# Extending the one-hot table lookup in the first chunk from five tiles to six, with the DMA-turned tiles starting one later

A Trainium2 kernel in raw Bass, reviewed for correctness before it was run.

## The reference

~~~python
import numpy as np
import jax
import jax.numpy as jnp
def _softmax(x, axis=-1):
    return jax.nn.softmax(x, axis=axis)
def _gelu(x):
    return jax.nn.gelu(x, approximate=True)
def _silu(x):
    return jax.nn.silu(x)
def _sigmoid(x):
    return jax.nn.sigmoid(x)
def _layernorm(x, axis=-1, eps=1e-05):
    m = jnp.mean(x, axis=axis, keepdims=True)
    v = jnp.var(x, axis=axis, keepdims=True)
    return (x - m) / jnp.sqrt(v + eps)
def _scatter_add(tgt, idx, src, axis=0):
    return tgt.at[idx].add(src)
def _segment_sum(src, seg, n):
    return jax.ops.segment_sum(src, seg, n)
kernel_name = 'mk_dlrm_tower_d1_rec_r8_b513ad'
def setup_inputs(seed: int=0):
    np.random.seed(seed)
    _w = jnp.asarray
    def _rec_inputs():
        import jax
        import jax.numpy as jnp
        _tk = jax.random.key(seed)
        dense_ctx = jax.random.normal(jax.random.fold_in(_tk, 190), (2048, 16), jnp.float32)
        ids = jnp.stack([jax.random.randint(jax.random.fold_in(_tk, 200 + f), (2048,), 0, v, jnp.int32) for f, v in enumerate([125000, 125000, 125000, 1000, 1000, 1250, 1250, 12500, 1250, 12500, 1250, 1250, 1250, 1250, 1000, 1000, 12500, 12500, 12500, 1000, 1250, 1250, 12500, 1250, 1250, 1000, 12500, 1250, 1250, 1000, 1000, 1000, 1000, 1000, 1250, 1250, 1000, 1000, 1250, 1000])], axis=1)
        tbl_0 = 0.05 * jax.random.normal(jax.random.fold_in(_tk, 500 + 0), (125000, 64), jnp.float32)
        tbl_1 = 0.05 * jax.random.normal(jax.random.fold_in(_tk, 500 + 1), (125000, 64), jnp.float32)
        tbl_2 = 0.05 * jax.random.normal(jax.random.fold_in(_tk, 500 + 2), (125000, 64), jnp.float32)
        tbl_3 = 0.05 * jax.random.normal(jax.random.fold_in(_tk, 500 + 3), (1000, 64), jnp.float32)
        tbl_4 = 0.05 * jax.random.normal(jax.random.fold_in(_tk, 500 + 4), (1000, 64), jnp.float32)
        tbl_5 = 0.05 * jax.random.normal(jax.random.fold_in(_tk, 500 + 5), (1250, 64), jnp.float32)
        tbl_6 = 0.05 * jax.random.normal(jax.random.fold_in(_tk, 500 + 6), (1250, 64), jnp.float32)
        tbl_7 = 0.05 * jax.random.normal(jax.random.fold_in(_tk, 500 + 7), (12500, 64), jnp.float32)
        tbl_8 = 0.05 * jax.random.normal(jax.random.fold_in(_tk, 500 + 8), (1250, 64), jnp.float32)
        tbl_9 = 0.05 * jax.random.normal(jax.random.fold_in(_tk, 500 + 9), (12500, 64), jnp.float32)
        tbl_10 = 0.05 * jax.random.normal(jax.random.fold_in(_tk, 500 + 10), (1250, 64), jnp.float32)
        tbl_11 = 0.05 * jax.random.normal(jax.random.fold_in(_tk, 500 + 11), (1250, 64), jnp.float32)
        tbl_12 = 0.05 * jax.random.normal(jax.random.fold_in(_tk, 500 + 12), (1250, 64), jnp.float32)
        tbl_13 = 0.05 * jax.random.normal(jax.random.fold_in(_tk, 500 + 13), (1250, 64), jnp.float32)
        tbl_14 = 0.05 * jax.random.normal(jax.random.fold_in(_tk, 500 + 14), (1000, 64), jnp.float32)
        tbl_15 = 0.05 * jax.random.normal(jax.random.fold_in(_tk, 500 + 15), (1000, 64), jnp.float32)
        tbl_16 = 0.05 * jax.random.normal(jax.random.fold_in(_tk, 500 + 16), (12500, 64), jnp.float32)
        tbl_17 = 0.05 * jax.random.normal(jax.random.fold_in(_tk, 500 + 17), (12500, 64), jnp.float32)
        tbl_18 = 0.05 * jax.random.normal(jax.random.fold_in(_tk, 500 + 18), (12500, 64), jnp.float32)
        tbl_19 = 0.05 * jax.random.normal(jax.random.fold_in(_tk, 500 + 19), (1000, 64), jnp.float32)
        tbl_20 = 0.05 * jax.random.normal(jax.random.fold_in(_tk, 500 + 20), (1250, 64), jnp.float32)
        tbl_21 = 0.05 * jax.random.normal(jax.random.fold_in(_tk, 500 + 21), (1250, 64), jnp.float32)
        tbl_22 = 0.05 * jax.random.normal(jax.random.fold_in(_tk, 500 + 22), (12500, 64), jnp.float32)
        tbl_23 = 0.05 * jax.random.normal(jax.random.fold_in(_tk, 500 + 23), (1250, 64), jnp.float32)
        tbl_24 = 0.05 * jax.random.normal(jax.random.fold_in(_tk, 500 + 24), (1250, 64), jnp.float32)
        tbl_25 = 0.05 * jax.random.normal(jax.random.fold_in(_tk, 500 + 25), (1000, 64), jnp.float32)
        tbl_26 = 0.05 * jax.random.normal(jax.random.fold_in(_tk, 500 + 26), (12500, 64), jnp.float32)
        tbl_27 = 0.05 * jax.random.normal(jax.random.fold_in(_tk, 500 + 27), (1250, 64), jnp.float32)
        tbl_28 = 0.05 * jax.random.normal(jax.random.fold_in(_tk, 500 + 28), (1250, 64), jnp.float32)
        tbl_29 = 0.05 * jax.random.normal(jax.random.fold_in(_tk, 500 + 29), (1000, 64), jnp.float32)
        tbl_30 = 0.05 * jax.random.normal(jax.random.fold_in(_tk, 500 + 30), (1000, 64), jnp.float32)
        tbl_31 = 0.05 * jax.random.normal(jax.random.fold_in(_tk, 500 + 31), (1000, 64), jnp.float32)
        tbl_32 = 0.05 * jax.random.normal(jax.random.fold_in(_tk, 500 + 32), (1000, 64), jnp.float32)
        tbl_33 = 0.05 * jax.random.normal(jax.random.fold_in(_tk, 500 + 33), (1000, 64), jnp.float32)
        tbl_34 = 0.05 * jax.random.normal(jax.random.fold_in(_tk, 500 + 34), (1250, 64), jnp.float32)
        tbl_35 = 0.05 * jax.random.normal(jax.random.fold_in(_tk, 500 + 35), (1250, 64), jnp.float32)
        tbl_36 = 0.05 * jax.random.normal(jax.random.fold_in(_tk, 500 + 36), (1000, 64), jnp.float32)
        tbl_37 = 0.05 * jax.random.normal(jax.random.fold_in(_tk, 500 + 37), (1000, 64), jnp.float32)
        tbl_38 = 0.05 * jax.random.normal(jax.random.fold_in(_tk, 500 + 38), (1250, 64), jnp.float32)
        tbl_39 = 0.05 * jax.random.normal(jax.random.fold_in(_tk, 500 + 39), (1000, 64), jnp.float32)
        _rk = jax.random.fold_in(_tk, 7)
        W_top1 = 0.0354441 * jax.random.normal(jax.random.fold_in(_tk, 801), (796, 512), jnp.float32)
        W_top2 = 0.0441942 * jax.random.normal(jax.random.fold_in(_tk, 802), (512, 256), jnp.float32)
        W_top3 = 0.0625 * jax.random.normal(jax.random.fold_in(_tk, 803), (256, 1), jnp.float32)
        b_top1 = jnp.zeros((512,), jnp.float32)
        b_top2 = jnp.zeros((256,), jnp.float32)
        return (dense_ctx, ids, tbl_0, tbl_1, tbl_2, tbl_3, tbl_4, tbl_5, tbl_6, tbl_7, tbl_8, tbl_9, tbl_10, tbl_11, tbl_12, tbl_13, tbl_14, tbl_15, tbl_16, tbl_17, tbl_18, tbl_19, tbl_20, tbl_21, tbl_22, tbl_23, tbl_24, tbl_25, tbl_26, tbl_27, tbl_28, tbl_29, tbl_30, tbl_31, tbl_32, tbl_33, tbl_34, tbl_35, tbl_36, tbl_37, tbl_38, tbl_39, W_top1, b_top1, W_top2, b_top2, W_top3)
    dense_ctx, ids, tbl_0, tbl_1, tbl_2, tbl_3, tbl_4, tbl_5, tbl_6, tbl_7, tbl_8, tbl_9, tbl_10, tbl_11, tbl_12, tbl_13, tbl_14, tbl_15, tbl_16, tbl_17, tbl_18, tbl_19, tbl_20, tbl_21, tbl_22, tbl_23, tbl_24, tbl_25, tbl_26, tbl_27, tbl_28, tbl_29, tbl_30, tbl_31, tbl_32, tbl_33, tbl_34, tbl_35, tbl_36, tbl_37, tbl_38, tbl_39, W_top1, b_top1, W_top2, b_top2, W_top3 = _rec_inputs()
    def _L0_rec_setup():
        import jax, jax.numpy as jnp
        import numpy as np
        B, N, E = (1024, 40, 64)
        P = N * (N - 1) // 2
        def _pair_indices(n):
            row, col = ([], [])
            for i in range(n - 1):
                for j in range(i + 1, n):
                    row.append(i)
                    col.append(j)
            return (np.asarray(row), np.asarray(col))
        key = jax.random.key(seed)
        k1, k2 = jax.random.split(key)
        inputs = jax.random.normal(k1, (B, N, E), dtype=jnp.float32)
        std = float(np.sqrt(2.0 / (E + E)))
        param = jax.random.normal(k2, (E, P, E), dtype=jnp.float32) * std
        return {'inputs': inputs, 'param': param}
    _L0_rec_all = _L0_rec_setup()
    _L0_rec_in = {k: v for k, v in _L0_rec_all.items() if k in ('param',)}
    del _L0_rec_all
    return {'dense_ctx': dense_ctx, 'ids': ids, 'tbl_0': tbl_0, 'tbl_1': tbl_1, 'tbl_2': tbl_2, 'tbl_3': tbl_3, 'tbl_4': tbl_4, 'tbl_5': tbl_5, 'tbl_6': tbl_6, 'tbl_7': tbl_7, 'tbl_8': tbl_8, 'tbl_9': tbl_9, 'tbl_10': tbl_10, 'tbl_11': tbl_11, 'tbl_12': tbl_12, 'tbl_13': tbl_13, 'tbl_14': tbl_14, 'tbl_15': tbl_15, 'tbl_16': tbl_16, 'tbl_17': tbl_17, 'tbl_18': tbl_18, 'tbl_19': tbl_19, 'tbl_20': tbl_20, 'tbl_21': tbl_21, 'tbl_22': tbl_22, 'tbl_23': tbl_23, 'tbl_24': tbl_24, 'tbl_25': tbl_25, 'tbl_26': tbl_26, 'tbl_27': tbl_27, 'tbl_28': tbl_28, 'tbl_29': tbl_29, 'tbl_30': tbl_30, 'tbl_31': tbl_31, 'tbl_32': tbl_32, 'tbl_33': tbl_33, 'tbl_34': tbl_34, 'tbl_35': tbl_35, 'tbl_36': tbl_36, 'tbl_37': tbl_37, 'tbl_38': tbl_38, 'tbl_39': tbl_39, 'W_top1': W_top1, 'b_top1': b_top1, 'W_top2': W_top2, 'b_top2': b_top2, 'W_top3': W_top3, 'L0_rec_param': _L0_rec_in['param']}
def reference(dense_ctx, ids, tbl_0, tbl_1, tbl_2, tbl_3, tbl_4, tbl_5, tbl_6, tbl_7, tbl_8, tbl_9, tbl_10, tbl_11, tbl_12, tbl_13, tbl_14, tbl_15, tbl_16, tbl_17, tbl_18, tbl_19, tbl_20, tbl_21, tbl_22, tbl_23, tbl_24, tbl_25, tbl_26, tbl_27, tbl_28, tbl_29, tbl_30, tbl_31, tbl_32, tbl_33, tbl_34, tbl_35, tbl_36, tbl_37, tbl_38, tbl_39, W_top1, b_top1, W_top2, b_top2, W_top3, L0_rec_param):
    import jax
    import jax.numpy as jnp
    def _L0_rec_ref(inputs, param):
        import jax, jax.numpy as jnp
        import numpy as np
        B, N, E = (1024, 40, 64)
        P = N * (N - 1) // 2
        def _pair_indices(n):
            row, col = ([], [])
            for i in range(n - 1):
                for j in range(i + 1, n):
                    row.append(i)
                    col.append(j)
            return (np.asarray(row), np.asarray(col))
        n = inputs.shape[1]
        rowidx, colidx = _pair_indices(n)
        p = inputs[:, rowidx]
        q = inputs[:, colidx]
        out = jnp.einsum('bie,fie,bif->bi', p, param, q)
        return out[:, None, :]
    e = jnp.stack([tbl_0[ids[:, 0]], tbl_1[ids[:, 1]], tbl_2[ids[:, 2]], tbl_3[ids[:, 3]], tbl_4[ids[:, 4]], tbl_5[ids[:, 5]], tbl_6[ids[:, 6]], tbl_7[ids[:, 7]], tbl_8[ids[:, 8]], tbl_9[ids[:, 9]], tbl_10[ids[:, 10]], tbl_11[ids[:, 11]], tbl_12[ids[:, 12]], tbl_13[ids[:, 13]], tbl_14[ids[:, 14]], tbl_15[ids[:, 15]], tbl_16[ids[:, 16]], tbl_17[ids[:, 17]], tbl_18[ids[:, 18]], tbl_19[ids[:, 19]], tbl_20[ids[:, 20]], tbl_21[ids[:, 21]], tbl_22[ids[:, 22]], tbl_23[ids[:, 23]], tbl_24[ids[:, 24]], tbl_25[ids[:, 25]], tbl_26[ids[:, 26]], tbl_27[ids[:, 27]], tbl_28[ids[:, 28]], tbl_29[ids[:, 29]], tbl_30[ids[:, 30]], tbl_31[ids[:, 31]], tbl_32[ids[:, 32]], tbl_33[ids[:, 33]], tbl_34[ids[:, 34]], tbl_35[ids[:, 35]], tbl_36[ids[:, 36]], tbl_37[ids[:, 37]], tbl_38[ids[:, 38]], tbl_39[ids[:, 39]]], axis=1)
    z = _L0_rec_ref(e, L0_rec_param)
    z = z.reshape(z.shape[0], -1)
    h = jnp.concatenate([z, dense_ctx], axis=1)
    h = jnp.maximum(h @ W_top1 + b_top1, 0.0)
    h = jnp.maximum(h @ W_top2 + b_top2, 0.0)
    y = h @ W_top3
    return y
_drawn_inputs = setup_inputs
def setup_inputs(seed=0):
    import zlib
    import numpy as np
    out = dict(_drawn_inputs(seed))
    spreads = {'b_top1': (0.0, 0.1), 'b_top2': (0.0, 0.1)}
    factors = {}
    for name, (base, spread) in spreads.items():
        noise = np.random.default_rng([zlib.crc32(name.encode()), seed]).standard_normal(out[name].shape)
        drawn = base * np.exp(spread * noise) if base else spread * noise
        out[name] = jnp.asarray(drawn.astype(out[name].dtype))
    for name, factor in factors.items():
        out[name] = (out[name] * factor).astype(out[name].dtype)
    return out
~~~

## The kernel before

This version passed the check below.

Parts that the change does not touch are left out, as marked.

~~~python
from contextlib import ExitStack
import concourse.bass as bass
from concourse import mybir
F32 = mybir.dt.float32
I32 = mybir.dt.int32
U16 = mybir.dt.uint16
ALU = mybir.AluOpType
ACT = mybir.ActivationFunctionType
AX = mybir.AxisListType
P = 128
E = 64
FIELDS = 40
BATCH = 2048
DENSE = 16
H1, H2 = 512, 256
TILES = FIELDS // 2
NB = 512
CHUNKS = BATCH // NB
BT = NB // P
FIXED = 4
ONE_HOT = (4, 5, 6, 7, 8)
APART = [(m, k) for m in range(FIXED, TILES) for k in range(FIXED, m + m % 2)]
INSIDE = [(m, k) for m in range(FIXED) for k in range(m + m % 2)]
ACROSS = [(m, k) for m in ONE_HOT for k in range(FIXED)]
UNITS = APART + INSIDE + ACROSS
BLOCKS = [(u, jj) for u, (m, k) in enumerate(UNITS) for jj in ((0, 1) if k < m else (0,))]
BLOCKS_OF = [[b for b, (v, _) in enumerate(BLOCKS) if v == u] for u in range(len(UNITS))]
WIDES = [(m, t) for m in range(FIXED, TILES) for t in range(BT)]
NW = BT * (TILES - FIXED)
WIDE_PAIRS = 4 * FIXED
ALL_TILES = CHUNKS * TILES
IDX = FIELDS * BT
PIECE = 6
W_SLOTS = 6
G_SLOTS = 3
PLANE_SLOTS = 2
RING = 7
PROD_SLOTS = 12
WIDE_SLOTS = 4
REDUCE_LAG = 4
COLS = 4
SUMS = 2 * COLS
Z_FIRSTS = [[0, 8, 16, 24, 30, 38]] + [[0, 7, 13, 19, 25, 33]] * (CHUNKS - 1)
ZS = [len(first) - 1 for first in Z_FIRSTS]
PARTS = 2
ZT = 7
Z_SLOTS = ZT + 3
DENSE_TILE = (3, 3, 3, 3)
DENSE_PART = DENSE // COLS
DENSE_AT = [[32 * i + 2 * SUMS // COLS * (first[t + 1] - first[t]) for i in range(COLS)]
            for first, t in zip(Z_FIRSTS, DENSE_TILE)]
SMALL = (3, 4, 14, 15, 19, 25, 29, 30, 31, 32)
OTHERS = [f for f in range(FIELDS) if f not in SMALL]
FIELD_AT = OTHERS[:2 * ONE_HOT[0]] + list(SMALL) + OTHERS[2 * ONE_HOT[0]:]
HOT_P, HOT_J, HOT_SPLIT = 125, 8, 112
HOT_AT = {0: (4, 5), 2: (6,), 10: (7,), 21: (8,)}
FIRST_TILES = [4, 5, 0, 6, 1, 7, 2, 8, 3]
IDX_AFTER = 0
KH1, KH2 = H1 // P, H2 // P
STEPS = KH1 + KH2 + 1
FIRST_TURNED = 9
TURN_AHEAD = 16
TILE_AHEAD = [26, 32, 29, 7, 15, 6, 2, 7, 8, 6, 9, 10, 12, 11, 5, 7, 20, 2, 22, 25]
STEP_AT = [None, [17, 24, 42, 50, 62, 66, 87], [36, 55, 90, 105, 128, 141, 167], [36, 55, 91, 105, 128, 141, 167]]
TURN_LAG = 11
GROUP_LAG = ([7, 2, 8, 6, 7, 3, 5, 7, 5, 7, 4, 4, 4, 4, 5, 5, 9, 5, 5, 5, 6, 6, 5, 7, 6, 6, 6, 7, 8, 8, 7, 7, 7, 7, 7, 8, 6, 7], [7, 6, 5, 3, 7, 5, 5, 8, 7, 6, 6, 6, 4, 4, 4, 6, 6, 5, 4, 6, 6, 7, 8, 8, 7, 6, 6, 5, 5, 3, 3, 3, 7])
BEHIND_LAST = 8
VECTOR_SUMS = [None, [3, 2, 0, 2, 1, 2, 0], [2, 1, 2, 2, 1, 1, 2], [2, 3, 3, 2, 2, 1, 1]]
VECTOR_TOO = [None, [(20, 60, 4)], [], []]
BY_ROW = [0.2, 0.7, 0, 0]
def pair(i, j):
    return i * FIELDS - i * (i + 1) // 2 + j - i - 1
def order(c):
    units = [("unit", u) for u in range(len(UNITS))]
    wides = [("wide", v) for v in range(len(WIDES))]
    items = []
    if c == 0:
        for n in range(len(FIRST_TILES)):
            items += [item for item in units if set(reads(UNITS[item[1]])) <= set(FIRST_TILES[:n + 1]) and item not in items]
        rest = wides[BT * (ONE_HOT[-1] + 1 - FIXED):]
        late = [item for item in units[:len(APART)] if item not in items]
    else:
        rest = wides
        late = units[len(APART):len(APART) + len(INSIDE)] + units[:len(APART)]
    row_first = [sum(UNITS[u][0] < m for _, u in late) for m in range(TILES + 1)]
    at = 0
    for i, (_, v) in enumerate(rest):
        m, t = WIDES[v]
        evenly = (len(late) - BEHIND_LAST) * i / (len(rest) - 1)
        by_row = row_first[m] + (row_first[m + 1] - row_first[m]) * t / BT
        place = max(at, round(BY_ROW[c] * by_row + (1 - BY_ROW[c]) * evenly))
        items += late[at:place] + [("wide", v)]
        at = place
    return items + late[at:]
def reads(unit):
    m, k = unit
    return (m, k) if k < m else (m, m - 1)
ORDERS = [order(c) for c in range(CHUNKS)]
NI = len(ORDERS[0])
ITEMS = [(c, kind, i) for c in range(CHUNKS) for kind, i in ORDERS[c]]
ALL_ITEMS = len(ITEMS)
PLACE = {item: n for n, item in enumerate(ITEMS)}
UNIT_ORDER = [[i for kind, i in ORDERS[c] if kind == "unit"] for c in range(CHUNKS)]
WIDE_ORDER = [[i for kind, i in ORDERS[c] if kind == "wide"] for c in range(CHUNKS)]
U_NUMBER = {own: n for n, own in enumerate((c, u) for c in range(CHUNKS) for u in UNIT_ORDER[c])}
ALL_UNITS = list(U_NUMBER)
W_NUMBER = {own: n for n, own in enumerate((c, v) for c in range(CHUNKS) for v in WIDE_ORDER[c])}
ALL_WIDES = list(W_NUMBER)
BLOCK_ORDER = [[b for u in UNIT_ORDER[c] for b in BLOCKS_OF[u]] for c in range(CHUNKS)]
GROUPS_IN = [first[-1] for first in Z_FIRSTS]
GROUP_FIRSTS = [[min(SUMS * g, len(BLOCK_ORDER[c])) for g in range(GROUPS_IN[c] + 1)] for c in range(CHUNKS)]
ALL_GROUPS = [(c, g) for c in range(CHUNKS) for g in range(GROUPS_IN[c])]
GROUP_NUMBER = {own: n for n, own in enumerate(ALL_GROUPS)}
def row_of(item):
    _, kind, i = item
    return UNITS[i][0] if kind == "unit" else WIDES[i][0]
def part_of(v):
    m = WIDES[v][0]
    return (m - FIXED) * WIDE_PAIRS // P
FIRST_OF = {}
for _n, _item in enumerate(ITEMS):
    FIRST_OF.setdefault((_item[0], row_of(_item)), _n)
def weight_plan():
    columns, place, pieces, at = [], {}, [], {}
    for c in range(CHUNKS):
        first = True
        for kind, i in ORDERS[c]:
            m = row_of((c, kind, i))
            if kind == "wide" and (c, m) in at:
                place[c, kind, i] = at[c, m]
                pieces[at[c, m][0]][2] = PLACE[c, kind, i]
                continue
            size = 1 if kind == "unit" else FIXED
            if first or pieces[-1][1] + size > PIECE:
                if first and c > 2:
                    start = chunk_start
                elif c > 2:
                    start = pieces[-1][0] + pieces[-1][1]
                else:
                    start = len(columns)
                if first and c == 2:
                    chunk_start = start
                pieces.append([start, 0, 0])
                first = False
            piece = pieces[-1]
            place[c, kind, i] = len(pieces) - 1, piece[1]
            if kind == "wide":
                at[c, m] = place[c, kind, i]
            if c < 3:
                columns += [(m, UNITS[i][1])] if kind == "unit" else [(m, k) for k in range(FIXED)]
            piece[1] += size
            piece[2] = max(piece[2], PLACE[c, kind, i])
    return columns, place, pieces
COLUMNS, WEIGHT_PLACE, PIECES = weight_plan()
MLP_BEHIND = 2 * W_SLOTS
IDX_BEHIND = {c: 2 + W_SLOTS + min(WEIGHT_PLACE[c - 1, kind, i][0] for kind, i in ORDERS[c - 1]) for c in range(2, CHUNKS)}
W1_AGAIN = 1 + W_SLOTS + min(p for p, piece in enumerate(PIECES) if piece[2] >= NI + STEP_AT[1][KH1 - 1])
def through(n):
    return 2 * (n + 1)
# ... lines 160 to 179 left out
LAST_WIDE = {}
# ... lines 181 to 183 left out
ALL_TURNS = list(dict.fromkeys(sorted(LAST_WIDE, key=lambda own: PLACE[own[0], "wide", LAST_WIDE[own]])))
TURN_NUMBER = {own: n for n, own in enumerate(ALL_TURNS)}
# ... lines 186 to 188 left out
def by_vector_at_step(c, s):
    n = c * NI + STEP_AT[c][s]
    seen = [v for v in WIDE_ORDER[c] if PLACE[c, "wide", v] < n - 1]
    return seen[-VECTOR_SUMS[c][s]:] if VECTOR_SUMS[c][s] else []
BY_VECTOR = {}
for _c in range(1, CHUNKS):
# ... lines 195 to 197 left out
    for _i, _v in enumerate(WIDE_ORDER[_c]):
        if (_c, _v) not in BY_VECTOR and any(_a <= PLACE[_c, "wide", _v] - _c * NI < _b and _i % _k == 0 for _a, _b, _k in VECTOR_TOO[_c]):
            BY_VECTOR[_c, _v] = PLACE[_c, "wide", _v] + 2
BY_VECTOR = dict(sorted(BY_VECTOR.items(), key=lambda own: (own[1], PLACE[own[0][0], "wide", own[0][1]])))
BY_VECTOR_AT = {}
for _own, _n in BY_VECTOR.items():
    BY_VECTOR_AT.setdefault(_n, []).append(_own)
def fixed_slot(c):
    return c % 2 * FIXED
def slot_of(tile):
    c, m = divmod(tile, TILES)
    if m < FIXED:
        return fixed_slot(c) + m, c // 2 + 1
    n = c * (TILES - FIXED) + m - FIXED - len(ONE_HOT)
    return 2 * FIXED + n % G_SLOTS, n // G_SLOTS + 1
def stationary(item):
    _, kind, i = item
    m = row_of(item)
    if kind == "unit":
        return reads(UNITS[i])
    return (m,)
def tiles_of(item):
    _, kind, i = item
    return stationary(item) if kind == "unit" else [*range(FIXED), WIDES[i][0]]
def last_reader(c, m):
    return max(PLACE[c, kind, i] for kind, i in ORDERS[c] if m in stationary((c, kind, i)))
def by_dma(tile):
    return tile >= FIRST_TURNED
def prep_wanted(tile):
    c, m = divmod(tile, TILES)
    if c > 0:
        first = min(n for n, item in enumerate(ITEMS) if item[0] == c and max(tiles_of(item)) >= m)
        return max(first - TILE_AHEAD[m], last_reader(c - 1, m) + 5)
    first = min(n for n, item in enumerate(ITEMS[:NI]) if m in tiles_of(item))
    return first if not by_dma(tile) else first - 2 - 3 * (m - ONE_HOT[-1]) // 2
PREP_AT = {}
for _tile in reversed(range(ALL_TILES)):
    PREP_AT[_tile] = prep_wanted(_tile)
    if by_dma(_tile) and _tile + 1 < ALL_TILES:
        PREP_AT[_tile] = min(PREP_AT[_tile], PREP_AT[_tile + 1])
def prep_at(tile):
    return PREP_AT[tile]
TILE_ORDER = FIRST_TILES + list(range(len(FIRST_TILES), ALL_TILES))
T_NUMBER = {tile: n for n, tile in enumerate(TILE_ORDER)}
PE_NUMBER = {tile: n for n, tile in enumerate(t for t in TILE_ORDER if not by_dma(t))}
DMA_TILES = [tile for tile in TILE_ORDER if by_dma(tile)]
DMA_NUMBER = {tile: n for n, tile in enumerate(DMA_TILES)}
GATHERED = [tile for tile in range(ALL_TILES) if tile not in ONE_HOT]
TILES_AT = {}
for _t in TILE_ORDER:
    TILES_AT.setdefault(prep_at(_t), []).append(_t)
STEPS_AT = {(_c + 1) * NI + STEP_AT[_c + 1][_s]: (_c, _s) for _c in range(CHUNKS - 1) for _s in range(STEPS)}
TURNS_AT = {turn_at(_i): _i for _i in range(len(ALL_TURNS))}
Z_ORDER = [item for _, item in sorted(
    [(group_at(GROUP_NUMBER[c, Z_FIRSTS[c][t + 1] - 1]) + 0.5, (c, t)) for c in range(CHUNKS) for t in range(ZS[c])]
    + [(turn_at(i) if turn_at(i) < ALL_ITEMS else 2 * ALL_ITEMS + i, (c, ZT - PARTS + h)) for i, (c, h) in enumerate(ALL_TURNS)])]
Z_NUMBER = {item: n for n, item in enumerate(Z_ORDER)}
def z_all(c):
    return max(Z_NUMBER[c, t] for t in range(ZT)) + 1
def bank_plan():
    takers = []
    for n in range(ALL_ITEMS):
        takers += [("tile", t) for t in TILES_AT.get(n, ()) if not by_dma(t)]
        if n in STEPS_AT:
            c, s = STEPS_AT[n]
            takers.append(("step", c * STEPS + s))
        if n in TURNS_AT:
            takers.append(("turn", TURNS_AT[n]))
# ... lines 266 to 275 left out
BANKS, BEFORE = bank_plan()
def tile_waits():
    waits, most = {}, 0
    for n, item in enumerate(ITEMS):
        need = max(T_NUMBER[item[0] * TILES + m] for m in tiles_of(item)) + 1
        if need > most:
            waits[n] = most = need
    return waits
TILE_WAITS = tile_waits()
def bilinear_tower(nc, tables, idx, hot_ids, dense_t, weights, w1z, b1c, w2p, b2c, w3c, out):
    with ExitStack() as ctx:
        def sb(name, shape, dt=F32):
            return ctx.enter_context(nc.sbuf_tensor(name, shape, dt))
        def ps(name, shape):
            return ctx.enter_context(nc.psum_tensor(name, shape, F32))
        def sem(name):
            return ctx.enter_context(nc.semaphore(name))
        idx_now = sb("idx_now", [P, 2, IDX], I32)
        rows = sb("rows", [P, 2 * FIXED + G_SLOTS, BT * 2 * E])
        words = sb("words", [P, 2, BT * P], U16)
        planes = sb("planes", [P, PLANE_SLOTS, 2, NB], U16)
        e_t = sb("e_t", [P, TILES, NB])
        w = sb("w", [P, W_SLOTS, PIECE * P])
        prod = sb("prod", [P, PROD_SLOTS, 2, NB])
        wide_prod = sb("wide_prod", [P, WIDE_SLOTS, 2, NB])
        z_b = sb("z_b", [P, PARTS, BT, P])
        z_t = sb("z_t", [P, Z_SLOTS, NB])
        w1 = sb("w1", [P, ZT * H1])
        w2 = sb("w2", [P, KH1, H2])
        w3 = sb("w3", [P, KH2, 32])
        b1 = sb("b1", [P, KH1])
        b2 = sb("b2", [P, KH2])
        h1 = sb("h1", [P, KH1, NB])
        h2 = sb("h2", [P, KH2, NB])
        ident = sb("ident", [P, P])
        strip = sb("strip", [P, 62])
        first_row = sb("first_row", [P, 1], I32)
        first_row_f = sb("first_row_f", [P, 1])
        y = h1[:, 0, 0:P]
        hot_table = [z_t[0:HOT_P, q, :] for q in range(len(SMALL))]
        hot_idx = [(w1[:, NB * q:NB * q + NB] if q < ZT else h1[:, q - ZT, :]).bitcast(I32) for q in range(len(SMALL))]
        hot = [wide_prod[0:HOT_P, q // 2, q % 2, :] for q in range(2 * WIDE_SLOTS)]
        ring = ps("ring", [P, RING, NB])
        z_ps = ps("z_ps", [P, NB])
        consts = sem("consts")
        strip_written = sem("strip_written")
        idx_in = sem("idx_in")
        mlp_in = sem("mlp_in")
        gathered = [sem(f"gathered{i}") for i in range(2 * FIXED + G_SLOTS)]
        w_in = [sem(f"w_in{i}") for i in range(W_SLOTS)]
        dense_in = sem("dense_in")
        hot_in = [sem(f"hot_in{i}") for i in range(len(ONE_HOT))]
        hot_ready = sem("hot_ready")
        hot_used = sem("hot_used")
        rows_known = sem("rows_known")
        transposed = sem("transposed")
        words_turned = sem("words_turned")
        planes_in = [sem(f"planes_in{i}") for i in range(PLANE_SLOTS)]
        e_ready = sem("e_ready")
        t_ready = sem("t_ready")
        t_free = sem("t_free")
        summed = sem("summed")
        reduced_s = sem("reduced_s")
        reduced_v = sem("reduced_v")
        turned = sem("turned")
        z_copied = sem("z_copied")
        step_ps = sem("step_ps")
        step_done = sem("step_done")
        y_out = sem("y_out")
        block = ctx.enter_context(nc.Block())
        def wait_reduced(engine, wides):
            by_vector = sum(own in BY_VECTOR for own in ALL_WIDES[:wides])
            if by_vector:
                engine.wait_ge(reduced_v, by_vector)
            if wides > by_vector:
                engine.wait_ge(reduced_s, wides - by_vector)
        def wait_turned(engine, c, v):
            before = TURN_NUMBER.get((c - 1, part_of(v)))
            if before is not None:
                engine.wait_ge(turned, before + 1)
        def fields(tiles, slots, t):
            if by_dma(tiles[0]):
                return rows[:, slots, :].rearrange("p k (f t e) -> p k f t e", f=2, t=BT)[:, :, :, t, :]
            return rows[:, slots, :].rearrange("p k (t f e) -> p k t f e", f=2, t=BT)[:, :, t, :, :]
        @block.sync
        def _(sp):
            def load(piece):
                slot = piece % W_SLOTS
                start, n, _ = PIECES[piece]
                sp.dma_start(w[:, slot, :n * P], weights[:, start * P:(start + n) * P]).then_inc(w_in[slot], 16)
            def load_w1(layout, t):
                sp.dma_start(w1[:, t * H1:t * H1 + H1],
                             w1z[:, (layout * ZT + t) * H1:(layout * ZT + t + 1) * H1]).then_inc(mlp_in, 16)
            def half_landed(tile):
                slot, use = slot_of(tile)
                sp.wait_ge(gathered[slot], 16 * BT * (2 * use - 1))
            def load_idx(c):
                sp.dma_start(idx_now[:, c % 2, :], idx[:, c * IDX:c * IDX + IDX]).then_inc(idx_in, 16)
            def load_tables(i):
                for h in range(2):
                    table = tables[2 * ONE_HOT[i] + h].rearrange("(p j) e -> p (j e)", j=HOT_J)
                    for part in (slice(0, HOT_SPLIT), slice(HOT_SPLIT, HOT_P)):
                        sp.dma_start(z_t[part, 2 * i + h, :], table[part, :]).then_inc(hot_in[i], 16)
            def turn_rows(tile):
                slot, use = slot_of(tile)
                k = DMA_NUMBER[tile]
                plane_slot = k % PLANE_SLOTS
                sp.wait_ge(gathered[slot], use * 2 * BT * 16)
                if k > 0:
                    sp.wait_ge(planes_in[(k - 1) % PLANE_SLOTS], 4 * 16 * ((k - 1) // PLANE_SLOTS + 1))
                sp.dma_start_transpose(
                    words[:, :, :].rearrange("p f (t b) -> p (f t) b", b=P),
                    rows[:, slot, :].bitcast(U16),
                ).then_inc(words_turned, 16)
                sp.wait_ge(words_turned, 16 * (k + 1))
                if k >= PLANE_SLOTS:
                    sp.wait_ge(e_ready, T_NUMBER[DMA_TILES[k - PLANE_SLOTS]] + 1)
                for f in range(2):
                    for h in range(2):
                        sp.dma_start(planes[E * f:E * f + E, plane_slot, h, :],
                                     words[h::2, f, :]).then_inc(planes_in[plane_slot], 16)
            load_idx(0)
            for i in range(2):
                load_tables(i)
            load(0)
            for i in range(2, len(ONE_HOT)):
                if i == len(ONE_HOT) - 2:
                    sp.wait_ge(gathered[slot_of(0)[0]], 2 * BT * 16)
                load_tables(i)
            for piece in range(1, W_SLOTS):
                half_landed(1 + piece // 2)
                load(piece)
            load_idx(1)
            to_turn = list(DMA_TILES)
            for piece in range(W_SLOTS, len(PIECES)):
                while to_turn and prep_at(to_turn[0]) - TURN_AHEAD <= PIECES[piece - W_SLOTS][2]:
                    turn_rows(to_turn.pop(0))
                sp.wait_ge(t_ready, through(PIECES[piece - W_SLOTS][2]))
                load(piece)
                if piece == MLP_BEHIND:
                    for dst, src in ((b1[:, :], b1c), (b2[:, :], b2c), (w3[:, :, :], w3c), (w2[:, :, :], w2p)):
                        sp.dma_start(dst, src).then_inc(mlp_in, 16)
                behind = piece - MLP_BEHIND - 1
                if 0 <= behind < 2 * ZT and behind % 2 == 0:
                    load_w1(0, behind // 2)
                behind = piece - W1_AGAIN
                if 0 <= behind < 2 * ZT and behind % 2 == 0:
                    sp.wait_ge(step_ps, KH1)
                    load_w1(1, behind // 2)
                for c in range(2, CHUNKS):
                    if piece == IDX_BEHIND[c]:
                        sp.wait_ge(words_turned, 16 * (DMA_NUMBER[(c - 1) * TILES - 1] + 1))
                        load_idx(c)
            for tile in to_turn:
                turn_rows(tile)
        @block.gpsimd
        def _(pool):
            nc.gpsimd.memset(ident[:, :], 0.0).then_inc(consts, 1)
            pool.wait_ge(consts, 1)
            nc.gpsimd.affine_select(out=ident[:, :], in_=ident[:, :], compare_op=ALU.not_equal, fill=1.0,
# ... lines 436 to 438 left out
            for tile in GATHERED:
                c, m = divmod(tile, TILES)
                slot, use = slot_of(tile)
                if c > 0 and m == 0:
# ... lines 443 to 445 left out
                elif use > 1:
                    last = max(t for t in GATHERED if t < tile and slot_of(t)[0] == slot)
                    if by_dma(last):
                        pool.wait_ge(words_turned, 16 * (DMA_NUMBER[last] + 1))
                    else:
                        pool.wait_ge(transposed, PE_NUMBER[last] + 1)
                for f in range(2):
                    for t in range(BT):
                        col = (m * 2 + f) * BT + t
                        nc.gpsimd.indirect_dma_start(
                            out=fields([tile], slice(slot, slot + 1), t)[:, 0, f, :], out_offset=None, in_=tables[m * 2 + f],
                            in_offset=bass.IndirectOffsetOnAxis(ap=idx_now[:, c % 2, col:col + 1], axis=0),
                        ).then_inc(gathered[slot], 16)
                    if c > 0 or m > 0 or f > 0:
                        pool.wait_ge(gathered[slot], 16 * BT * (f + 1 + 2 * (use - 1)))
        @block.scalar
        def _(act):
            for i in range(len(ONE_HOT)):
                for h in range(2):
                    q = 2 * i + h
                    act.dma_start(hot_idx[q], hot_ids[q:q + 1, :].broadcast_to([P, NB])).then_inc(hot_in[i], 16)
            def prepare(tile):
                c, m = divmod(tile, TILES)
                if by_dma(tile):
                    plane_slot, use = DMA_NUMBER[tile] % PLANE_SLOTS, DMA_NUMBER[tile] // PLANE_SLOTS + 1
                    act.wait_ge(planes_in[plane_slot], 4 * 16 * use)
                else:
                    act.wait_ge(transposed, PE_NUMBER[tile] + 1)
                if c > 0:
                    act.wait_ge(t_free, through(last_reader(c - 1, m)))
                if by_dma(tile):
                    nc.scalar.activation(e_t[:, m, :].bitcast(U16).rearrange("p (b h) -> p b h", h=2),
                                         planes[:, plane_slot, :, :].rearrange("p h b -> p b h"),
                                         ACT.Copy).then_inc(e_ready, 1)
                else:
                    nc.scalar.activation(e_t[:, m, :], ring[:, BANKS["tile", tile][0], :], ACT.Copy).then_inc(e_ready, 1)
            def z_slot(c, t):
                number = Z_NUMBER[c, t]
                if number >= Z_SLOTS:
                    act.wait_ge(step_ps, Z_ORDER[number - Z_SLOTS][0] * STEPS + KH1)
                return number % Z_SLOTS
            def copy_z(c, t):
                slot = z_slot(c, t)
                act.wait_ge(summed, GROUP_NUMBER[c, Z_FIRSTS[c][t + 1] - 1] + 1)
                nc.scalar.activation(z_t[:, slot, :], z_ps[:, :], ACT.Copy).then_inc(z_copied, 1)
                if t == DENSE_TILE[c]:
                    act.wait_ge(z_copied, Z_NUMBER[c, t] + 1)
                    for part, row in enumerate(DENSE_AT[c]):
                        act.dma_start(z_t[row:row + DENSE_PART, slot, :],
                                      dense_t[DENSE_PART * part:DENSE_PART * part + DENSE_PART,
                                              c * NB:c * NB + NB]).then_inc(dense_in, 16)
            def copy_part(turn):
                c, h = ALL_TURNS[turn]
                slot = z_slot(c, ZT - PARTS + h)
                act.wait_ge(turned, turn + 1)
                nc.scalar.activation(z_t[:, slot, :], ring[:, BANKS["turn", turn][0], :],
                                     ACT.Copy).then_inc(z_copied, 1)
            def reduce(c, v):
# ... lines 504 to 506 left out
                act.wait_ge(t_free, through(PLACE[c, "wide", v]))
                h, first = divmod((m - FIXED) * WIDE_PAIRS, P)
                for jj in range(2):
                    for i in range(2 * FIXED):
                        products = wide_prod[:, slot, jj, E * i:E * i + E]
                        col = first + 2 * FIXED * jj + i
                        last = nc.scalar.activation(products, products, ACT.Copy, accum_out=z_b[:, h, t, col:col + 1])
                last.then_inc(reduced_s, 1)
            def finish_step(c, s):
                src = ring[:, BANKS["step", c * STEPS + s][0], :]
                act.wait_ge(step_ps, c * STEPS + s + 1)
                if s < KH1:
                    if s == 0 and c > 0:
                        act.wait_ge(y_out, 16 * BT * c)
                    nc.scalar.activation(h1[:, s, :], src, ACT.Relu, bias=b1[:, s:s + 1]).then_inc(step_done, 1)
                elif s < KH1 + KH2:
                    h = s - KH1
                    nc.scalar.activation(h2[:, h, :], src, ACT.Relu, bias=b2[:, h:h + 1]).then_inc(step_done, 1)
                else:
                    nc.scalar.activation(y, src[:, 0:P], ACT.Copy).then_inc(step_done, 1)
                    act.wait_ge(step_done, (c + 1) * STEPS)
                    for r in range(BT):
                        act.dma_start(out[:, c * NB + P * r:c * NB + P * r + P], y[32 * r:32 * r + 1, :]).then_inc(y_out, 16)
            for n in range(ALL_ITEMS + max(GROUP_LAG[1]) + 1):
                for tile in TILES_AT.get(n, ()):
                    prepare(tile)
                if n == NI:
                    act.wait_ge(mlp_in, (4 + ZT) * 16)
                if n in STEPS_AT:
                    finish_step(*STEPS_AT[n])
# ... lines 537 to 542 left out
                if 0 <= done < ALL_ITEMS and ITEMS[done][1] == "wide":
                    c, _, v = ITEMS[done]
                    if (c, v) not in BY_VECTOR:
                        reduce(c, v)
            for turn in range(len(ALL_TURNS)):
# ... lines 548 to 550 left out
            for s in range(STEPS):
                finish_step(c, s)
            act.wait_ge(y_out, 16 * BT * CHUNKS)
        @block.vector
        def _(dve):
# ... lines 556 to 558 left out
            nc.vector.memset(strip[E:P, 31:32], 1.0).then_inc(strip_written, 1)
            nc.vector.memset(z_b[:, 0, :, 0:WIDE_PAIRS * (FIRST_TURNED - FIXED)], 0.0).then_inc(strip_written, 1)
            def unit(n, c, u):
                m, k = UNITS[u]
# ... lines 563 to 566 left out
                for j, bank in enumerate(banks):
                    dve.wait_ge(t_ready, 2 * n + j + 1)
                    if k == m:
                        half = slice(E * j, E * j + E)
                        nc.vector.tensor_tensor(dst[half, 0, :], ring[half, bank, :], e_t[half, m - 1 + j, :],
                                                ALU.mult).then_inc(t_free, 1)
                    else:
                        nc.vector.tensor_tensor(dst[:, j, :], ring[:, bank, :], e_t[:, k, :],
                                                ALU.mult).then_inc(t_free, 1)
            def wide(n, c, v):
# ... lines 577 to 581 left out
                src = ring[:, :, :].rearrange("p b (k f e) -> p b k f e", k=FIXED, f=2)
                fixed = [c * TILES + k for k in range(FIXED)]
                for j, bank in enumerate(BANKS["item", n]):
                    dve.wait_ge(t_ready, 2 * n + j + 1)
# ... lines 586 to 588 left out
            def reduce(c, v):
                m, t = WIDES[v]
                h, first = divmod((m - FIXED) * WIDE_PAIRS, P)
                wait_turned(dve, c, v)
                dve.wait_ge(t_free, through(PLACE[c, "wide", v]))
                nc.vector.tensor_reduce(z_b[:, h, t, first:first + WIDE_PAIRS],
                                        wide_prod[:, W_NUMBER[c, v] % WIDE_SLOTS, :, :].rearrange(
                                            "p j (i f) -> p (j i) f", f=E), AX.X, ALU.add).then_inc(reduced_v, 1)
            def one_hot(tile):
                i = ONE_HOT.index(tile)
                dve.wait_ge(hot_in[i], 6 * 16)
                for j in range(HOT_J):
                    for h in range(2):
                        number = (i * HOT_J + j) * 2 + h
                        if number >= len(hot):
                            before = number - len(hot)
                            if before % (2 * HOT_J) == 2 * HOT_J - 1:
                                dve.wait_ge(transposed, PE_NUMBER[ONE_HOT[before // (2 * HOT_J)]] + 1)
                            else:
                                dve.wait_ge(hot_used, before + 1 - before // (2 * HOT_J))
                        nc.vector.tensor_scalar(hot[number % len(hot)], hot_idx[2 * i + h][0:HOT_P, :], first_row_f[0:HOT_P, :],
                                                float(j), ALU.subtract, ALU.is_equal).then_inc(hot_ready, 1)
            dve.wait_ge(rows_known, 1)
            nc.vector.tensor_copy(first_row_f[:, :], first_row[:, :]).then_inc(rows_known, 1)
            dve.wait_ge(rows_known, 2)
            for n, (c, kind, i) in enumerate(ITEMS):
                for tile in HOT_AT.get(n, ()):
                    one_hot(tile)
                for own in BY_VECTOR_AT.get(n, ()):
                    reduce(*own)
                if kind == "unit":
                    unit(n, c, i)
                else:
                    wide(n, c, i)
        @block.tensor
        def _(pe):
            pe.wait_ge(consts, 2)
            pe.wait_ge(strip_written, 4)
            def take_bank(taker, i=0):
                before, bank = BEFORE[taker][i], BANKS[taker][i]
                if before is not None:
                    kind, n = before
                    if kind == "turn":
                        pe.wait_ge(z_copied, Z_NUMBER[ALL_TURNS[n][0], ZT - PARTS + ALL_TURNS[n][1]] + 1)
                    elif kind == "item":
                        pe.wait_ge(t_free, 2 * n + BANKS[before].index(bank) + 1)
                    else:
                        pe.wait_ge(*{"tile": (e_ready, T_NUMBER.get(n, 0) + 1), "step": (step_done, n + 1)}[kind])
                return ring[:, bank, :]
            def look_up_tile(tile):
                i = ONE_HOT.index(tile)
                dst = take_bank(("tile", tile))
                pe.wait_ge(hot_in[i], 6 * 16)
                for j in range(HOT_J):
                    for h in range(2):
                        number = (i * HOT_J + j) * 2 + h
                        pe.wait_ge(hot_ready, number + 1)
                        last = nc.tensor.matmul(dst[E * h:E * h + E, :], hot_table[2 * i + h][:, E * j:E * j + E],
                                                hot[number % len(hot)], start=j == 0, stop=j == HOT_J - 1)
                        if (j, h) != (HOT_J - 1, 1):
                            last.then_inc(hot_used, 1)
                last.then_inc(transposed, 1)
            def transpose_tile(tile):
                slot, use = slot_of(tile)
                pe.wait_ge(gathered[slot], use * 2 * BT * 16)
                dst = take_bank(("tile", tile))
                for t in range(BT):
                    last = nc.tensor.transpose(dst[:, P * t:P * t + P], rows[:, slot, 2 * E * t:2 * E * t + 2 * E], ident[:, :])
                last.then_inc(transposed, 1)
            def turn_part(turn):
                c, h = ALL_TURNS[turn]
                wait_reduced(pe, W_NUMBER[c, LAST_WIDE[c, h]] + 1)
                dst = take_bank(("turn", turn))
                for t in range(BT):
                    last = nc.tensor.transpose(dst[:, P * t:P * t + P], z_b[:, h, t, :], ident[:, :])
                last.then_inc(turned, 1)
            def bilinear(n, c, kind, i):
# ... lines 666 to 672 left out
                diagonal = kind == "unit" and UNITS[i][1] == m
                for b, jj in enumerate((1, 0) if diagonal else (0, 1)):
                    field = slice(E * jj, E * jj + E)
                    dst = take_bank(("item", n), b)
                    if kind == "unit":
                        nc.tensor.matmul(dst, w[field, slot, P * o:P * o + P],
                                         e_t[field, m - 1 if diagonal and b == 0 else m, :],
                                         start=True, stop=True).then_inc(t_ready, 1)
                    else:
# ... lines 682 to 710 left out
            def tower_step(c, s):
                dst = take_bank(("step", c * STEPS + s))
                if s < KH1:
                    if s == 0:
                        pe.wait_ge(mlp_in, (4 + (ZT if c == 0 else 2 * ZT)) * 16)
                        pe.wait_ge(z_copied, z_all(c))
                        pe.wait_ge(dense_in, (c + 1) * 16 * COLS)
                    for t in range(ZT):
                        last = layer1(c, s, t, dst, t == 0, t == ZT - 1)
                elif s < KH1 + KH2:
                    pe.wait_ge(step_done, c * STEPS + KH1)
                    for k in range(KH1):
                        last = layer2(s - KH1, k, dst)
                else:
                    pe.wait_ge(step_done, c * STEPS + KH1 + KH2)
                    for k in range(KH2):
                        last = layer3(k, dst)
# ... lines 728 to 775 left out
            for k in range(KH2):
                pe.wait_ge(step_done, c * STEPS + KH1 + k + 1)
                last = layer3(k, banks[KH2])
            last.then_inc(step_ps, 1)
def kernel(**inputs):
# ... lines 781 to 834 left out
    def dram(name, a):
        return nc.dram_tensor(name, a.shape, mybir.dt.from_np(a.dtype), kind="ExternalInput").ap()
    table_aps = [dram(f"tbl_{f}", a) for f, a in enumerate(tables)]
    aps = {name: dram(name, a) for name, a in arrays.items()}
    out = nc.dram_tensor("y_out_dram", (1, BATCH), F32, kind="ExternalOutput").ap()
# ... lines 840 to 845 left out
~~~

## The change

The change makes tile 9 of chunk 0 a one-hot lookup tile. Two more 1000-row tables are fetched whole and looked up with matmuls, which spares that tile its indirect gathers and its DMA transpose. The two extra tables sit in the `e_t` planes of tiles 18 and 19, and the extra index rows sit in `h1` and `h2`, all idle at that time. The item order stays as it was through `EARLY_HOT`. The vector engine builds the new one-hot operands at item 30, ahead of the first item that needs tile 9.

~~~diff
--- before.py
+++ after.py
@@ -17,12 +17,13 @@
 NB = 512
 CHUNKS = BATCH // NB
 BT = NB // P
 FIXED = 4
-ONE_HOT = (4, 5, 6, 7, 8)
+ONE_HOT = (4, 5, 6, 7, 8, 9)
+EARLY_HOT = ONE_HOT[:5]
 APART = [(m, k) for m in range(FIXED, TILES) for k in range(FIXED, m + m % 2)]
 INSIDE = [(m, k) for m in range(FIXED) for k in range(m + m % 2)]
-ACROSS = [(m, k) for m in ONE_HOT for k in range(FIXED)]
+ACROSS = [(m, k) for m in EARLY_HOT for k in range(FIXED)]
 UNITS = APART + INSIDE + ACROSS
 BLOCKS = [(u, jj) for u, (m, k) in enumerate(UNITS) for jj in ((0, 1) if k < m else (0,))]
 BLOCKS_OF = [[b for b, (v, _) in enumerate(BLOCKS) if v == u] for u in range(len(UNITS))]
 WIDES = [(m, t) for m in range(FIXED, TILES) for t in range(BT)]
@@ -48,18 +49,18 @@
 DENSE_TILE = (3, 3, 3, 3)
 DENSE_PART = DENSE // COLS
 DENSE_AT = [[32 * i + 2 * SUMS // COLS * (first[t + 1] - first[t]) for i in range(COLS)]
             for first, t in zip(Z_FIRSTS, DENSE_TILE)]
-SMALL = (3, 4, 14, 15, 19, 25, 29, 30, 31, 32)
+SMALL = (3, 4, 14, 15, 19, 25, 29, 30, 31, 32, 33, 36)
 OTHERS = [f for f in range(FIELDS) if f not in SMALL]
 FIELD_AT = OTHERS[:2 * ONE_HOT[0]] + list(SMALL) + OTHERS[2 * ONE_HOT[0]:]
 HOT_P, HOT_J, HOT_SPLIT = 125, 8, 112
-HOT_AT = {0: (4, 5), 2: (6,), 10: (7,), 21: (8,)}
-FIRST_TILES = [4, 5, 0, 6, 1, 7, 2, 8, 3]
+HOT_AT = {0: (4, 5), 2: (6,), 10: (7,), 21: (8,), 30: (9,)}
+FIRST_TILES = [4, 5, 0, 6, 1, 7, 2, 8, 3, 9]
 IDX_AFTER = 0
 KH1, KH2 = H1 // P, H2 // P
 STEPS = KH1 + KH2 + 1
-FIRST_TURNED = 9
+FIRST_TURNED = 10
 TURN_AHEAD = 16
 TILE_AHEAD = [26, 32, 29, 7, 15, 6, 2, 7, 8, 6, 9, 10, 12, 11, 5, 7, 20, 2, 22, 25]
 STEP_AT = [None, [17, 24, 42, 50, 62, 66, 87], [36, 55, 90, 105, 128, 141, 167], [36, 55, 91, 105, 128, 141, 167]]
 TURN_LAG = 11
@@ -74,11 +75,11 @@
     units = [("unit", u) for u in range(len(UNITS))]
     wides = [("wide", v) for v in range(len(WIDES))]
     items = []
     if c == 0:
-        for n in range(len(FIRST_TILES)):
+        for n in range(len(FIRST_TILES) - 1):
             items += [item for item in units if set(reads(UNITS[item[1]])) <= set(FIRST_TILES[:n + 1]) and item not in items]
-        rest = wides[BT * (ONE_HOT[-1] + 1 - FIXED):]
+        rest = wides[BT * (EARLY_HOT[-1] + 1 - FIXED):]
         late = [item for item in units[:len(APART)] if item not in items]
     else:
         rest = wides
         late = units[len(APART):len(APART) + len(INSIDE)] + units[:len(APART)]
@@ -228,9 +229,9 @@
     if c > 0:
         first = min(n for n, item in enumerate(ITEMS) if item[0] == c and max(tiles_of(item)) >= m)
         return max(first - TILE_AHEAD[m], last_reader(c - 1, m) + 5)
     first = min(n for n, item in enumerate(ITEMS[:NI]) if m in tiles_of(item))
-    return first if not by_dma(tile) else first - 2 - 3 * (m - ONE_HOT[-1]) // 2
+    return first if not by_dma(tile) else first - 2 - 3 * (m - EARLY_HOT[-1]) // 2
 PREP_AT = {}
 for _tile in reversed(range(ALL_TILES)):
     PREP_AT[_tile] = prep_wanted(_tile)
     if by_dma(_tile) and _tile + 1 < ALL_TILES:
@@ -311,10 +312,11 @@
         strip = sb("strip", [P, 62])
         first_row = sb("first_row", [P, 1], I32)
         first_row_f = sb("first_row_f", [P, 1])
         y = h1[:, 0, 0:P]
-        hot_table = [z_t[0:HOT_P, q, :] for q in range(len(SMALL))]
-        hot_idx = [(w1[:, NB * q:NB * q + NB] if q < ZT else h1[:, q - ZT, :]).bitcast(I32) for q in range(len(SMALL))]
+        hot_table = [z_t[0:HOT_P, q, :] if q < Z_SLOTS else e_t[0:HOT_P, TILES - 1 - q + Z_SLOTS, :] for q in range(len(SMALL))]
+        hot_idx = [(w1[:, NB * q:NB * q + NB] if q < ZT else h1[:, q - ZT, :] if q < ZT + KH1 else
+                    h2[:, q - ZT - KH1, :]).bitcast(I32) for q in range(len(SMALL))]
         hot = [wide_prod[0:HOT_P, q // 2, q % 2, :] for q in range(2 * WIDE_SLOTS)]
         ring = ps("ring", [P, RING, NB])
         z_ps = ps("z_ps", [P, NB])
         consts = sem("consts")
@@ -374,9 +376,9 @@
             def load_tables(i):
                 for h in range(2):
                     table = tables[2 * ONE_HOT[i] + h].rearrange("(p j) e -> p (j e)", j=HOT_J)
                     for part in (slice(0, HOT_SPLIT), slice(HOT_SPLIT, HOT_P)):
-                        sp.dma_start(z_t[part, 2 * i + h, :], table[part, :]).then_inc(hot_in[i], 16)
+                        sp.dma_start(hot_table[2 * i + h][part, :], table[part, :]).then_inc(hot_in[i], 16)
             def turn_rows(tile):
                 slot, use = slot_of(tile)
                 k = DMA_NUMBER[tile]
                 plane_slot = k % PLANE_SLOTS
@@ -398,9 +400,9 @@
             for i in range(2):
                 load_tables(i)
             load(0)
             for i in range(2, len(ONE_HOT)):
-                if i == len(ONE_HOT) - 2:
+                if i == len(EARLY_HOT) - 2:
                     sp.wait_ge(gathered[slot_of(0)[0]], 2 * BT * 16)
                 load_tables(i)
             for piece in range(1, W_SLOTS):
                 half_landed(1 + piece // 2)
~~~

## The check

The check is the build for the chip, then a run in the instruction-level simulator with its race detector on. The run must end, and the outputs must be finite and agree with the reference within bounds. The ways it can end:

A. it passes
B. a data race: two accesses to the same memory (SBUF, PSUM or DRAM) that nothing orders, a PSUM bank conflict among them
C. a semaphore race: a wait that different increments can meet, or an increment or clear that is not ordered with a wait and can change what the wait sees
D. deadlock or hang: instructions wait on each other for ever, whether the build finds the cycle, the simulator stops, or the run times out
E. NaN or inf turns up in an output or on the way
F. wrong values: finite, but they differ from the reference by more than the check allows
G. a read of memory that was never written or still holds another tile's data, or an access out of bounds
H. the build refuses the kernel: no space, an operand or instruction that the hardware rules do not allow, or a check of the builder such as low-precision accumulation
I. the chip stops the program with an error

## The review, before the run

**Fields and shapes: safe.** `SMALL` now has 12 fields, each with a 1000-row table (33 and 36 included), and 125 × 8 = 1000. `FIELD_AT` is 8 + 12 + 20 = 40 entries, so tiles 4 to 9 hold exactly the small fields. `slot_of` starts at tile 10 with n = 10 − 4 − 6 = 0 and runs on without a gap.

**Borrowed storage: safe.** q = 10 and 11 map to `e_t` planes 19 and 18, and their index rows to `h1[:, 3]` and `h2[:, 0]`. The lookup's last matmul increments `transposed`. The scalar engine waits on it in `prepare(9)`, before it prepares tiles 18 and 19 or runs any `finish_step`.

**`hot_in`: safe.** Four table DMAs plus two index DMAs give 96, which matches `6 * 16`.

**`z_b` memset: safe.** It now covers columns 0 to 95. Tile 9's reductions overwrite columns 80 to 95 later, ordered through `strip_written`, `t_ready` and `t_free`.

**`wide_prod` reuse by the first wide item: safe on its own.** That item's `t_ready` follows the lookup in PE order.

**Item order.** Chunk 0 still opens with units over tiles 4, 5, 0, 6, 1, 7, 2, 8, 3. The running counts are 0, 2, 4, 7, 12, 18, 24, 31, 40. Tile 6 is therefore first used at item 4, tile 7 at 12, tile 8 at 24 and tile 3 at 31. Tile 9 is first used at item 40, the first wide. `prep_wanted` returns `first` for tiles that are not turned by DMA, so `PREP_AT[9]` = 40. `bank_plan` puts the tile's bank there too, through `TILES_AT.get(n, ())`.

**Least trusted place: `30: (9,)` in `HOT_AT`.** The old entries lead the lookup by 0, 2, 2 and 3 items. The new one leads by 10.

`one_hot(9)` makes 16 operands, numbers 80 to 95, in 8 slots of `wide_prod`. Numbers 80 to 87 reuse slots that tile 8 releases, and they go through. Number 88 has `before` = 80 and waits for `hot_used` ≥ 81 − 5 = 76. Five finished tiles give only 5 × 15 = 75. The 76th increment comes from the first matmul of `look_up_tile(9)`. The vector engine therefore stops in front of item 30 until the PE reaches that lookup.

The PE must first issue items 30 to 39. Each takes two banks of `RING = 7`, and only the vector engine frees them, through `t_free`. Items 30, 31 and 32 take six banks, and tile 3's transpose at item 31 takes the seventh. With rotating banks, item 33 needs item 30's first bank, so it waits for `t_free` ≥ 2 · 30 + 1 = 61. The count stands at 60 because item 30 has not run on the vector engine. Cleverer allocation could reuse tile 3's bank, but that gains only one bank; 20 are needed before item 40.

This is a cycle: the vector engine waits on `hot_used` from the PE, and the PE waits on `t_free` from the vector engine. The scalar engine then waits too, and the run cannot end.

The old spacing shows the limit. Tile 8 at 21 against 24 needs 3 × 2 + 1 = 7 banks, which exactly fills the ring. An entry for tile 9 that fits would be 37 or later.

**What could overturn this.** The PE's main loop is not shown. It would have to run the lookup by about item 33, out of step with the `TILES_AT` order in `bank_plan`. Nothing shown suggests that.

Chances: A 8%, B 3%, C 1%, D 83%, E 1%, F 2%, G 1%, H 1%, I 0%.

Forecast: D

## The result

The version deadlocked.

~~~text
DeadlockException: Deadlock detected!
simulate(): machine quiescent with 60 timeline(s) still parked — deadlock:
  core 0 I-108: parked on SemWait { wait: SyncWait { sync_type: semaphore, id: 136, ant_name: Some("t_ready"), wait_mode: sem_ge_imm, wait_value: Some(72), wait_reg: None }, receive_overhead_ns: 0 }
  core 0 I-11835: parked on DeviceAcquire { device: Engine { engine: PE, component: WAIT_STAGE }, role: OTHER, parts: DeviceParts { mask: 65535, mode: 0 } }
  core 0 I-11835: parked on SemWait { wait: SyncWait { sync_type: semaphore, id: 137, ant_name: Some("t_free"), wait_mode: sem_ge_imm, wait_value: Some(61), wait_reg: None }, receive_overhead_ns: 29 }
  core 0 I-11837: parked on DeviceAcquire { device: Engine { engine: PE, component: WAIT_STAGE }, role: OTHER, parts: DeviceParts { mask: 65535, mode: 0 } }
  core 0 I-11839: parked on DeviceAcquire { device: Engine { engine: PE, component: WAIT_STAGE }, role: OTHER, parts: DeviceParts { mask: 65535, mode: 0 } }
  core 0 I-11841: parked on DeviceAcquire { device: Engine { engine: PE, component: WAIT_STAGE }, role: OTHER, parts: DeviceParts { mask: 65535, mode: 0 } }
  core 0 I-11843: parked on DeviceAcquire { device: Engine { engine: PE, component: WAIT_STAGE }, role: OTHER, parts: DeviceParts { mask: 65535, mode: 0 } }
  core 0 I-11844: parked on DeviceAcquire { device: Engine { engine: PE, component: WAIT_STAGE }, role: OTHER, parts: DeviceParts { mask: 65535, mode: 0 } }
  core 0 I-11845: parked on DeviceAcquire { device: Engine { engine: PE, component: WAIT_STAGE }, role: OTHER, parts: DeviceParts { mask: 65535, mode: 0 } }
  core 0 I-11846: parked on DeviceAcquire { device: Engine { engine: PE, component: WAIT_STAGE }, role: OTHER, parts: DeviceParts { mask: 65535, mode: 0 } }
  core 0 I-11847: parked on DeviceAcquire { device: Engine { engine: PE, component: ISSUE_QUEUE }, role: OTHER, parts: DeviceParts { mask: 65535, mode: 0 } }
  core 0 I-1237: parked on SemWait { wait: SyncWait { sync_type: semaphore, id: 132, ant_name: Some("words_turned"), wait_mode: sem_ge_imm, wait_value: Some(32), wait_reg: None }, receive_overhead_ns: 8 }
  core 0 I-3049: parked on SemWait { wait: SyncWait { sync_type: semaphore, id: 131, ant_name: Some("transposed"), wait_mode: sem_ge_imm, wait_value: Some(10), wait_reg: None }, receive_overhead_ns: 8 }
  core 0 I-3051: parked on DeviceAcquire { device: Engine { engine: Activation, component: WAIT_STAGE }, role: OTHER, parts: DeviceParts { mask: 65535, mode: 0 } }
[cut]
~~~

## The repair

A later version passed the same check. Against the failing version:

~~~diff
--- before.py
+++ after.py
@@ -48,19 +48,19 @@
 Z_SLOTS = ZT + 3
 DENSE_TILE = (3, 3, 3, 3)
 DENSE_PART = DENSE // COLS
 DENSE_AT = [[32 * i + 2 * SUMS // COLS * (first[t + 1] - first[t]) for i in range(COLS)]
             for first, t in zip(Z_FIRSTS, DENSE_TILE)]
 SMALL = (3, 4, 14, 15, 19, 25, 29, 30, 31, 32, 33, 36)
 OTHERS = [f for f in range(FIELDS) if f not in SMALL]
 FIELD_AT = OTHERS[:2 * ONE_HOT[0]] + list(SMALL) + OTHERS[2 * ONE_HOT[0]:]
 HOT_P, HOT_J, HOT_SPLIT = 125, 8, 112
-HOT_AT = {0: (4, 5), 2: (6,), 10: (7,), 21: (8,), 30: (9,)}
+HOT_AT = {0: (4, 5), 2: (6,), 10: (7,), 21: (8,), 37: (9,)}
 FIRST_TILES = [4, 5, 0, 6, 1, 7, 2, 8, 3, 9]
 IDX_AFTER = 0
 KH1, KH2 = H1 // P, H2 // P
 STEPS = KH1 + KH2 + 1
 FIRST_TURNED = 10
 TURN_AHEAD = 16
 TILE_AHEAD = [26, 32, 29, 7, 15, 6, 2, 7, 8, 6, 9, 10, 12, 11, 5, 7, 20, 2, 22, 25]
 STEP_AT = [None, [17, 24, 42, 50, 62, 66, 87], [36, 55, 90, 105, 128, 141, 167], [36, 55, 91, 105, 128, 141, 167]]
 TURN_LAG = 11
~~~

## Why

**Code order.** The vector loop calls `one_hot(tile)` for the tiles of `HOT_AT.get(n, ())` before it runs item n. With `30: (9,)` it builds tile 9's operands ahead of item 30's products. On the tensor engine the consumer, `look_up_tile(9)`, belongs to item 40. Units over the first nine tiles of `FIRST_TILES` fill items 0 to 39, item 40 is the first that reads tile 9, and `prep_wanted` returns that place.

**The vector engine's wait.** Tile 9 is i = 5 in `ONE_HOT`, so its operands are numbers 80 to 95, in eight slots of `wide_prod`. Numbers 80 to 87 reuse slots that tile 8's lookup releases. Number 88 has `before` = 80 and waits for `hot_used` at 80 + 1 − 5 = 76. Each lookup increments it 15 times, so five finished lookups give 75. The 76th increment is on the first matmul of `look_up_tile(9)`. The vector engine therefore stops before item 30 with `t_free` at 2 · 30 = 60.

**The tensor engine's wait.** It must issue items 30 to 39 first, two banks each, out of `RING = 7`. In turn, item 30 takes two banks, tile 3's transpose (first used at item 31) one, and items 31 and 32 two each: seven. Item 33 then needs item 30's first bank, and `take_bank` waits for `t_free` at 2 · 30 + 0 + 1 = 61. The tool prints that wait: `Some("t_free")` with `wait_value: Some(61)`, on an instruction also parked at the PE wait stage. Only the vector engine's item 30 could raise the count.

So the vector engine waits for a matmul that stands behind item 33 on the tensor engine, and item 33 waits for a product that stands behind the operands on the vector engine.

**The other parked lines follow.** `transposed` at 10 is the scalar engine in `prepare(9)`, since `PE_NUMBER[9]` is 9. `t_ready` at 72 is `through(35)`, a weight load waiting for items the tensor engine has not issued. `words_turned` at 32 asks for the second turned tile. It fits the gather that wants that tile's row slot back.

**The repair.** The only changed line is `HOT_AT`, where `30: (9,)` becomes `37: (9,)`. Before it stalls, the vector engine now finishes items 0 to 36 and frees their banks. The tensor engine needs six banks for items 37 to 39 and one for the lookup: exactly seven. The lookup starts, `hot_used` reaches 76, and both move on. No wait is dropped or weakened, so this cures the cycle and does not hide it. The margin is zero: one more item would need nine banks by the same count (36 not run). The borrowed planes in `e_t`, `h1` and `h2`, `FIRST_TURNED = 10` and the `EARLY_HOT` split stay and passed, so they did not cause the hang by themselves.

**Not settled.** The vector engine's own parked line is not in the printed text; its wait at 76 is derived from the code. The body of `bank_plan` and the tensor engine's main loop are left out. The rotation of banks is inferred, though 61 is the value it predicts.

## On a chip

It would hang on a chip too: the two engines wait on each other's semaphores, and no timing changes 75 into 76 or 60 into 61. This rests on the code; the Trainium skill's page "Debugging Trainium Hangs" lists an unsatisfiable set of semaphore waits as a kernel-level cause of a hang. No chip run is shown.

## The review in hindsight

The review was right, in letter and in mechanism. The deciding step was to set the new entry's lead beside the old ones: "The old entries lead the lookup by 0, 2, 2 and 3 items. The new one leads by 10." It then turned both sides into semaphore values, `hot_used` 76 against 75 and `t_free` 61 against 60. The tool printed the 61.

The counting of the ring was exact: items 30 to 32 and tile 3's transpose fill seven banks, so the block falls on item 30's first bank. The check against tile 8, 21 against 24 with 3 × 2 + 1 = 7 banks, gave the limit of 37, which is the value the repair uses. It also said openly that the left-out main loop of the tensor engine could overturn the forecast. No real flaw shows.

## What to carry to other kernels

When one engine builds operands ahead of the engine that consumes them, and also frees that engine's banks, the lead has a limit. If the operands do not all fit in their slots, the builder stalls until the consumer starts, so every bank the consumer takes in between must already be free or be freed by another engine. Count those banks against the ring for each new entry in such a schedule, transposes included: here a lead of three items took 6 + 1 = 7 banks and passed, and a lead of ten hung.
